# A change to a kernel

A Trainium2 kernel in raw Bass. Each change is traced through the code before it is run; then its result is given, and at the end why.

## The inputs

From the reference program:

~~~python
kernel_name = 'mk_seq_postln_d1_jaxref_r8_7ab0b0'
_drawn_inputs = setup_inputs
def setup_inputs(seed: int=0):
    np.random.seed(seed)
    _w = jnp.asarray
    def _L0_attn_setup():
        import jax, jax.numpy as jnp
        import numpy as np
        import math
        HIDDEN = 128
        HEADS = 16
        HEAD = HIDDEN // HEADS
        B, N = (2, 256)
        NEG_INF = -10000.0
        key = jax.random.key(seed)
        k1, k2, k3, k4, k5 = jax.random.split(key, 5)
        s = 1.0 / math.sqrt(HIDDEN)
        return {'encodings': jax.random.normal(k1, (B, N, HIDDEN), dtype=jnp.float32), 'attn_w': jax.random.uniform(k2, (3 * HIDDEN, HIDDEN), minval=-s, maxval=s, dtype=jnp.float32), 'attn_b': jax.random.uniform(k3, (3 * HIDDEN,), minval=-s, maxval=s, dtype=jnp.float32), 'out_w': jax.random.uniform(k4, (HIDDEN, HIDDEN), minval=-s, maxval=s, dtype=jnp.float32), 'out_b': jax.random.uniform(k5, (HIDDEN,), minval=-s, maxval=s, dtype=jnp.float32)}
    _L0_attn_in = _L0_attn_setup()
    def _L0_ffn_setup():
        import jax, jax.numpy as jnp
        import numpy as np
        INT8_MAX = 127.0
        def _absmax_scale(x, axes):
            amax = jnp.max(jnp.abs(x), axis=axes, keepdims=True)
            return jnp.maximum(amax, 1e-12) / INT8_MAX
        key = jax.random.key(seed)
        k1, k2 = jax.random.split(key)
        lhs = jax.random.normal(k1, (4, 1024, 128), dtype=jnp.float32)
        rhs = jax.random.normal(k2, (128, 128), dtype=jnp.float32)
        return {'lhs': lhs, 'rhs': rhs}
    _L0_ffn_in = _L0_ffn_setup()
    _d = {'L0_attn_encodings': _L0_attn_in['encodings'], 'L0_attn_attn_w': _L0_attn_in['attn_w'], 'L0_attn_attn_b': _L0_attn_in['attn_b'], 'L0_attn_out_w': _L0_attn_in['out_w'], 'L0_attn_out_b': _L0_attn_in['out_b'], 'L0_ffn_rhs': _L0_ffn_in['rhs']}
    _x0 = _d['L0_attn_encodings']
    _d['L0_attn_encodings'] = jax.random.normal(jax.random.fold_in(jax.random.key(seed), 1), (16, 256, 128), dtype=_x0.dtype)
    del _x0
    return _d
def setup_inputs(seed=0):
    import zlib
    import numpy as np
    out = dict(_drawn_inputs(seed))
    spreads = {}
    factors = {}
    for name, (base, spread) in spreads.items():
        noise = np.random.default_rng([zlib.crc32(name.encode()), seed]).standard_normal(out[name].shape)
        drawn = base * np.exp(spread * noise) if base else spread * noise
        out[name] = jnp.asarray(drawn.astype(out[name].dtype))
    for name, factor in factors.items():
        out[name] = (out[name] * factor).astype(out[name].dtype)
    return out
~~~

## The kernel

This version passes the check below. Parts that the changes do not touch are left out, as marked.

~~~python
import concourse.bass as bass
from concourse import mybir
from contextlib import ExitStack
F32 = mybir.dt.float32
BF16 = mybir.dt.bfloat16
ACT = mybir.ActivationFunctionType
ALU = mybir.AluOpType
AX = mybir.AxisListType
NBATCH, TOK, DIM = 16, 256, 128
HEADS, HD = 16, 8
PAIRS = HEADS // 2
TILES = TOK // 128
KB = 64
PARTS = 3
Q_PART = (1, 0, 0, 2, 1, 0)
K_PART = (0, 0, 1, 0, 1, 2)
PART_SLOTS = (2, 1, 0, 0, 0, 0, 1, 2)
RUNS = ((1, 0), (4, 5))
assert all(PART_SLOTS[RUNS[w][r // 3] + r % 3] == part[r] for w, part in enumerate((Q_PART, K_PART)) for r in range(6))
NPROD = len(Q_PART)
ROWS = HD * NPROD
SHIFT_ROW = 124
DEPTH = SHIFT_ROW + 4
WARM = 10
QK_RING, XT_RING, RING = 4, 4, 3
SCALE = float(HD) ** -0.5
MASKED = -1e30
MAGIC = 12582912.0
INT8_MAX = 127.0
EPS = 1e-5
UNITS = [(b * KB, 4 * g + o, n) for g in range(2)
         for b, n in ((0, 2), (1, 2), (2, 4), (3, 4)) for o in range(0, 4, n)]
NU = len(UNITS)
LEAD = 10
PV_GROUPS = [(0, 1), (2, 3), (4,), (5,), (6, 7), (8, 9), (10,), (11,)]
NPV = len(PV_GROUPS)
PV_OF_UNIT = {u: n for n, us in enumerate(PV_GROUPS) for u in us}
ACT_BANKS, DVE_BANKS = 4, 3
ACT_EXTRAS = {1: [("v", 1)], 6: [("q", 4)], 7: [("k", 4)], 8: [("heads", -1)], 11: [("zq", -2)]}
DVE_EXTRAS = {2: [("ffn", -3)], 4: [("shift", 1)], 5: [("pv", -1)], 11: [("out", -1)]}
def real(b):
    return 0 <= b < NBATCH
def every_phase():
    return range(-4, NBATCH + 3)
def phases(phase, before={}):
    for b in every_phase():
        if b in before:
            before[b]()
        phase(b)
def max_unit(b, u):
    ahead, unit = divmod(u + LEAD, NU)
    return b + 1 + ahead, unit
def ring_places(unit_of, extras):
    names = []
    for b in every_phase():
        for u in range(NU):
            names.append(unit_of(b, u))
            names += [(what, b + ahead) for what, ahead in extras.get(u, ())]
    return {name: place for place, name in enumerate(n for n in names if real(n[1]))}
ACT_AT = ring_places(lambda b, u: ("exp", b, u), ACT_EXTRAS)
DVE_AT = ring_places(lambda b, u: ("max", *max_unit(b, u)), DVE_EXTRAS)
def build_program(nc, x, xt, wqkv_t, bqkv, wo_t, bo, rhs_t, out):
    ctx = ExitStack()
    with ctx:
        def sb(name, shape, dt=F32):
            return ctx.enter_context(nc.sbuf_tensor(name, shape, dt))
        def ps(name, shape, dt=F32):
            return ctx.enter_context(nc.psum_tensor(name, shape, dt))
        def sem(name):
            return ctx.enter_context(nc.semaphore(name))
        wqkv = sb("wqkv", [128, 3, DIM])
        wo = sb("wo", [128, DIM])
        bias = sb("bias", [128, 3])
        bo_all = sb("bo_all", [128, DIM])
        bo_sum = sb("bo_sum", [128, DIM])
# ... lines 76 to 92 left out
        xt_in = [sb(f"xt_in{i}", [128, TOK]) for i in range(XT_RING)]
# ... lines 94 to 103 left out
        shift = sb("shift", [128, 2, 32], BF16)
# ... lines 105 to 107 left out
        heads = sb("heads", [128, TILES, DIM])
# ... lines 109 to 112 left out
        zq = sb("zq", [128, TILES, DIM])
        zq_t = sb("zq_t", [128, TOK], BF16)
        zscale = sb("zscale", [128, 3, TILES])
        ffn = sb("ffn", [128, TILES, DIM])
# ... lines 117 to 121 left out
        image = [[nc.dram_tensor(f"image{w}{i}", (128, NPROD, TOK), BF16, kind="Internal").ap()
                  for i in range(QK_RING)] for w in "qk"]
        act_bank = [ps(f"act_bank{i}", [128, 512]) for i in range(ACT_BANKS)]
# ... lines 125 to 138 left out
        xt_loaded = [sem(f"xt_loaded{i}") for i in range(XT_RING)]
# ... lines 140 to 143 left out
        act_filled = sem("act_filled")
        act_emptied = sem("act_emptied")
        dve_filled = sem("dve_filled")
        dve_emptied = sem("dve_emptied")
        per = {}
        def signal(name, n=1):
            s = sem(name)
            per[name] = n
            return name, s
# ... lines 153 to 155 left out
        shift_made = signal("shift_made", 2)
# ... lines 157 to 168 left out
        def wait(eng, sig, b, n=None):
            if real(b):
                eng.wait_ge(sig[1], per[sig[0]] * b + (per[sig[0]] if n is None else n))
        def wait_ring(eng, sems, b, each, n=1):
            if real(b):
                eng.wait_ge(sems[b % len(sems)], 16 * (each * (b // len(sems)) + n))
        def wait_place(eng, semaphore, at, name):
            if real(name[1]):
                eng.wait_ge(semaphore, at[name] + 1)
        def tiles_of(bank, u):
            key, _, n = UNITS[u]
            e = TOK - key
            return bank[:, 0:n * e].rearrange("k (p q) -> k p q", q=e)
        POOL_FIRST = 14
        POOL_ROWS = POOL_FIRST + 2 * (QK_RING - 2)
        POOL_SETUP = POOL_ROWS + 3 * RING
        DVE_SETUP = 10
        block = ctx.enter_context(nc.Block())
        @block.sync
        def _(sp):
            sp.dma_start(xt_in[0][:, :], xt[0]).then_inc(xt_loaded[0], 16)
            sp.dma_start(wqkv[:, :, :], wqkv_t).then_inc(w_in, 16)
            sp.dma_start(bias[:, :], bqkv).then_inc(bias_in, 16)
            sp.dma_start(wo[:, :], wo_t).then_inc(wo_in, 16)
            sp.dma_start(bo_all[:, :], bo.rearrange("(a n) -> a n", a=1).to_broadcast([128, DIM])).then_inc(wo_in, 16)
            sp.dma_start(rhst[:, :], rhs_t).then_inc(rhs_in, 16)
            sp.dma_start(xt_in[1][:, :], xt[1]).then_inc(xt_loaded[1], 16)
            def load_xt(b):
                if not real(b) or b < 2:
                    return
                wait_place(sp, act_emptied, ACT_AT, ("v", b - XT_RING))
                sp.dma_start(xt_in[b % XT_RING][:, :], xt[b]).then_inc(xt_loaded[b % XT_RING], 16)
            def load_x(b):
                if not real(b):
                    return
                wait(sp, xb_made, b - RING)
                sp.dma_start(x_in[b % RING][:, :, :],
                             x[b].rearrange("(t p) d -> p t d", p=128)).then_inc(x_loaded[b % RING], 16)
            def write_image(b, half):
                if not real(b):
                    return
                wait(sp, qk_split, b, 3 + half)
                if half == 0:
                    wait_ring(sp, qk_loaded, b - QK_RING, 4, 4)
                for w in range(2):
                    at = RUNS[w][half]
                    sp.dma_start(image[w][b % QK_RING][:, 3 * half:3 * half + 3, :],
                                 qk_parts[b % 2][:, at:at + 3, :]).then_inc(image_written[b % QK_RING], 16)
            def read_image(b):
                if not real(b):
                    return
                wait_ring(sp, image_written, b, 4, 4)
                wait_place(sp, act_filled, ACT_AT, ("exp", b - QK_RING, NU - 1))
                slot = b % QK_RING
                for s in range(2):
                    rows = slice(s * ROWS, (s + 1) * ROWS)
                    q = image[0][slot].rearrange("(p s i) r q -> s (i r) p q", s=2, i=HD)
                    k = image[1][slot].rearrange("(p s i) r q -> s (i r) p q", s=2, i=HD)
                    sp.dma_start(q_move[slot][rows, :, :], q[s]).then_inc(qk_loaded[slot], 16)
                    sp.dma_start(k_stat[slot][rows, :, s, :], k[s]).then_inc(qk_loaded[slot], 16)
            def load_shift(b):
                if not real(b):
                    return
                wait_place(sp, dve_emptied, DVE_AT, ("shift", b))
                wait_place(sp, act_filled, ACT_AT, ("exp", b - QK_RING, NU - 1))
                for part in range(2):
                    row = SHIFT_ROW + 2 * part
                    sp.dma_start(q_move[b % QK_RING][row:row + 2, :, :].rearrange("s p (c q) -> s (p c) q", q=32),
                                 shift[:, part, :]).then_inc(shift_loaded, 16)
            def store(b):
                if not real(b):
                    return
                wait(sp, o_made, b)
                sp.dma_start(out[b].rearrange("(t p) d -> p t d", p=128), o[:, :, :]).then_inc(stored, 16)
            def set_shift_rows(slots):
                for i in slots:
                    sp.dma_start(k_stat[i][SHIFT_ROW:DEPTH, :, :, :],
                                 shift_on[SHIFT_ROW:DEPTH, :, :].unsqueeze(1).to_broadcast([4, PAIRS, 2, TOK])).then_inc(ones_loaded, 16)
            def first_rows_stand():
                sp.wait_ge(rows_set, 1)
                sp.wait_ge(pool_setup, 1)
            def next_rows_stand():
                sp.wait_ge(rows_set, 2)
                sp.wait_ge(pool_setup, POOL_FIRST)
                set_shift_rows((0, 1))
            def last_rows_stand():
                sp.wait_ge(pool_setup, POOL_ROWS)
                set_shift_rows(range(2, QK_RING))
            def phase(b):
                write_image(b + 3, 1)
                load_x(b)
                read_image(b + 3)
                load_xt(b + 5)
                load_shift(b + 1)
                write_image(b + 4, 0)
                store(b - 3)
# ... lines 265 to 267 left out
        def _(pool):
            done = [0]
            def step(ins):
                done[0] += 1
                ins.then_inc(pool_setup, 1)
                pool.wait_ge(pool_setup, done[0])
# ... lines 274 to 287 left out
            for row in (SHIFT_ROW, SHIFT_ROW + 2):
                step(pool.affine_select(out=shift_on[:, :, :], in_=shift_on[:, :, :], compare_op=ALU.not_equal, fill=1.0,
                                        base=-row, pattern=[[-1, 2], [0, TOK]], channel_multiplier=1))
            step(pool.memset(q_move[1][:, :, :].bitcast(F32), 0.0))
            assert done[0] == POOL_FIRST, done[0]
            def last_rows():
                for i in range(2, QK_RING):
                    step(pool.memset(q_move[i][:, :, :].bitcast(F32), 0.0))
                    step(pool.memset(k_stat[i][:, :, :, :].bitcast(F32), 0.0))
                assert done[0] == POOL_ROWS, done[0]
            def rest_of_setup():
                for i in range(RING):
                    step(pool.memset(v_stat[i][:, :, :, :], 0.0))
                for i in range(RING):
                    step(pool.memset(v_stat[i][0:64, :, :, HD:HD + 1], 1.0))
                    step(pool.memset(v_stat[i][64:128, :, :, 16 + HD:16 + HD + 1], 1.0))
                assert done[0] == POOL_SETUP, done[0]
            def split(b, last):
                if not real(b) or b == 0:
                    return
                first, second, third = part[b % 2]
                if not last:
                    wait_place(pool, act_emptied, ACT_AT, ("k", b))
                    wait(pool, qk_split, b - 1)
                    pool.tensor_tensor(qk_rest[:, :, :], qk_f[:, :, :], first,
                                       ALU.subtract).then_inc(qk_split[1], 1)
                    pool.tensor_copy(first_again[b % 2], first).then_inc(qk_split[1], 1)
                else:
                    wait(pool, qk_split, b, 3)
                    pool.tensor_tensor(third, qk_rest[:, :, :], second,
                                       ALU.subtract).then_inc(qk_split[1], 1)
            def add_bias(b):
                if not real(b):
                    return
                wait_ring(pool, x_loaded, b, 1)
                wait_place(pool, dve_emptied, DVE_AT, ("out", b - 1))
                pool.tensor_tensor(xb[:, :, :], x_in[b % RING][:, :, :],
                                   bo_sum[:, :].unsqueeze(1).to_broadcast([128, TILES, DIM]),
                                   ALU.add).then_inc(xb_made[1], 1)
            def norm_factors(b, n, have, made):
                if not real(b):
                    return
                t, m = rstd[n], moments[n]
                wait(pool, have, b)
                pool.tensor_scalar(t[:, 0, :], m[:, :, 1], EPS, 1.0, ALU.add, ALU.mult).then_inc(made[1], 1)
                wait(pool, made, b, 1)
                pool.tensor_tensor(t[:, 0, :], t[:, 0, :], minus_half[:, :], ALU.pow).then_inc(made[1], 1)
                wait(pool, made, b, 2)
                pool.tensor_tensor(t[:, 1, :], m[:, :, 0], t[:, 0, :], ALU.mult).then_inc(made[1], 1)
                wait(pool, made, b, 3)
                pool.tensor_scalar(t[:, 1, :], t[:, 1, :], -1.0, 0.0, ALU.mult, ALU.add).then_inc(made[1], 1)
            def add_residual(b):
                if not real(b):
                    return
                wait_place(pool, dve_emptied, DVE_AT, ("ffn", b))
                wait(pool, o_made, b - 1)
                pool.tensor_tensor(r[:, :, :], ffn[:, :, :], z[b % RING][:, :, :], ALU.add).then_inc(r_made[1], 1)
            def sum_stands():
                pool.wait_ge(dve_setup, DVE_SETUP)
            def phase(b):
                norm_factors(b - 2, 0, y_stats, rstd_made)
                add_bias(b - 1)
                add_residual(b - 3)
                norm_factors(b - 3, 1, r_stats, rstd2_made)
                split(b + 4, False)
                split(b + 4, True)
            phases(phase, {-3: last_rows, -1: rest_of_setup, 1: sum_stands})
        @block.scalar
        def _(act):
            def exponentials(b, u):
                if not real(b):
                    return
                key, p0, n = UNITS[u]
                cols = n * (TOK - key)
                at = ACT_AT["exp", b, u]
                wait(act, pv_done, b - 1, PV_OF_UNIT[u] + 1)
                act.wait_ge(act_filled, at + 1)
                act.activation(probs[u][:, 0:cols], act_bank[at % ACT_BANKS][:, 0:cols], ACT.Exp,
                               scale=SCALE).then_inc(act_emptied, 1)
            def qk_from_psum(b, w):
                if not real(b):
                    return
                at = ACT_AT["qk"[w], b]
                if w == 0:
                    wait(act, qk_split, b - 1, 1)
                    wait_ring(act, image_written, b - 2, 4, 4)
                act.wait_ge(act_filled, at + 1)
                src = act_bank[at % ACT_BANKS][:, 0:TOK]
                first, whole = part[b % 2][0][:, w, :], qk_f[:, w, :]
                if w == 1:
                    src = src.rearrange("c (b k) -> c b k", b=4)
                    first, whole = (d.rearrange("c (k b) -> c b k", b=4) for d in (first, whole))
                act.activation(first, src, ACT.Identity, bias=bias[:, w:w + 1])
                act.activation(whole, src, ACT.Identity, bias=bias[:, w:w + 1]).then_inc(act_emptied, 1)
            def v_from_psum(b):
                if not real(b):
                    return
                at = ACT_AT["v", b]
                if b == 0:
                    act.wait_ge(pool_setup, POOL_SETUP)
                wait(act, pv_done, b - RING)
                act.wait_ge(act_filled, at + 1)
                for s in range(2):
                    half = slice(64 * s, 64 * s + 64)
                    src = act_bank[at % ACT_BANKS][half, 0:TOK].rearrange("k (b p i) -> k b p i", b=4, i=HD)
                    last = act.activation(v_stat[b % RING][half, :, :, 16 * s:16 * s + HD], src, ACT.Copy)
                last.then_inc(act_emptied, 1)
            def pv_from_psum(b):
                if not real(b):
                    return
                wait(act, pv_done, b)
                wait_place(act, dve_filled, DVE_AT, ("pv", b - 1))
                act.activation(heads_t[:, :, :], pv_bank[:, :, :], ACT.Copy).then_inc(pv_out[1], 1)
            def heads_from_psum(b):
                if not real(b):
                    return
                at = ACT_AT["heads", b]
                wait_place(act, dve_filled, DVE_AT, ("out", b - 1))
                act.wait_ge(act_filled, at + 1)
                act.activation(heads_d[:, :], act_bank[at % ACT_BANKS][:, 0:TOK], ACT.Copy).then_inc(act_emptied, 1)
            def norm1(b):
                if not real(b):
                    return
                wait(act, rstd_made, b)
                wait_place(act, dve_emptied, DVE_AT, ("ffn", b - RING))
                for t in range(TILES):
                    act.activation(z[b % RING][:, t, :], y[:, t, :], ACT.Identity, bias=rstd[0][:, 1, t:t + 1],
                                   scale=rstd[0][:, 0, t:t + 1]).then_inc(z_made[1], 1)
            def round_z(b):
                if not real(b):
                    return
                wait(act, zscale_made, b)
                wait_place(act, act_filled, ACT_AT, ("zq", b - 1))
                for t in range(TILES):
                    act.activation(zq[:, t, :], z[b % RING][:, t, :], ACT.Copy, bias=MAGIC,
                                   scale=zscale[:, 2, t:t + 1]).then_inc(zq_made[1], 1)
            def zq_from_psum(b):
                if not real(b):
                    return
                at = ACT_AT["zq", b]
                wait_place(act, dve_filled, DVE_AT, ("ffn", b - 1))
                act.wait_ge(act_filled, at + 1)
                act.activation(zq_t[:, :], act_bank[at % ACT_BANKS][:, 0:TOK], ACT.Copy,
                               bias=-MAGIC).then_inc(act_emptied, 1)
            def norm2(b):
                if not real(b):
                    return
                wait(act, rstd2_made, b)
                if real(b - 1):
                    act.wait_ge(stored, 16 * b)
                for t in range(TILES):
                    act.activation(o[:, t, :], r[:, t, :], ACT.Identity, bias=rstd[1][:, 1, t:t + 1],
                                   scale=rstd[1][:, 0, t:t + 1]).then_inc(o_made[1], 1)
            act.wait_ge(warm_zeroed, 1)
            act.activation(table_taken[:, :], warm[:, 0:1], ACT.Exp).then_inc(warmed, 1)
            act.wait_ge(bias_in, 16)
            def phase(b):
                for u in range(NU):
                    exponentials(b, u)
                    if u == 1:
                        v_from_psum(b + 1)
                    if u == 3:
                        pv_from_psum(b - 1)
                    if u == 4:
                        norm1(b - 2)
                    if u == 6:
                        qk_from_psum(b + 4, 0)
                    if u == 7:
                        qk_from_psum(b + 4, 1)
                    if u == 8:
                        heads_from_psum(b - 1)
                    if u == 9:
                        round_z(b - 2)
                    if u == 10:
                        norm2(b - 3)
                    if u == 11:
                        zq_from_psum(b - 2)
            phases(phase)
        @block.vector
        def _(dve):
            def step(ins, n):
                ins.then_inc(dve_setup, 1)
                dve.wait_ge(dve_setup, n)
            dve.memset(warm[:, :].bitcast(F32), 0.0).then_inc(warm_zeroed, 1)
            for i in range(2):
                dve.memset(k_stat[i][:, :, :, :].bitcast(F32), 0.0).then_inc(rows_set, 1)
            dve.memset(part_max[:, :, :], MASKED).then_inc(rows_set, 1)
            dve.wait_ge(rows_set, 3)
            def rhs_scales():
                dve.wait_ge(pool_setup, 10)
                dve.wait_ge(bias_in, 16)
                step(dve.tensor_scalar(bv_all[:, :], ones[:, :], bias[:, 2:3], None, ALU.mult), 1)
                dve.wait_ge(rhs_in, 16)
                step(dve.tensor_reduce(rcol[:, 0:1], rhst[:, :], op=ALU.max, axis=AX.X, apply_absolute_value=True), 2)
                step(dve.tensor_scalar(rcol[:, 1:2], rcol[:, 0:1], 1e-12, 1.0 / INT8_MAX, ALU.max, ALU.mult), 3)
                step(dve.reciprocal(rcol[:, 2:3], rcol[:, 1:2]), 4)
            def set_up():
                step(dve.tensor_scalar(rhs_int[:, :], rhst[:, :], rcol[:, 2:3], MAGIC, ALU.mult, ALU.add), 5)
                step(dve.tensor_scalar(rhs_tq[:, :], rhs_int[:, :], MAGIC, None, ALU.subtract), 6)
                step(dve.tensor_scalar(rhs_diag[:, :], ident[:, :], rcol[:, 1:2], None, ALU.mult), 7)
                dve.wait_ge(pe_setup, 2)
                dve.wait_ge(wo_in, 32)
                step(dve.tensor_tensor(bo_sum[:, :], pv_bank[:, 0, 0:DIM], bo_all[:, :], ALU.add), 8)
                step(dve.tensor_copy(rhs_scale[:, :], pv_bank[:, 0, DIM:2 * DIM]), 9)
                dve.wait_ge(pe_setup, 3)
                dve.tensor_copy(rhs_q[:, :], pv_bank[:, 1, 0:64].bitcast(BF16)).then_inc(dve_setup, 1)
            def maxima(b, u):
                if not real(b):
                    return
                key, p0, n = UNITS[u]
                blk = key // KB
                at = DVE_AT["max", b, u]
                o32 = part_max[:, blk, :].rearrange("k (p c) -> k p c", c=8)[:, p0:p0 + n, 2 * blk:8]
                if u == 0:
                    wait(dve, max_joined, b - 1)
                dve.wait_ge(dve_filled, at + 1)
                dve.tensor_reduce(o32, dve_bank[at % DVE_BANKS][:, 0:n * (TOK - key)].rearrange("k (c q) -> k c q", q=32),
                                  op=ALU.max, axis=AX.X, apply_transpose=True).then_inc(dve_emptied, 1)
            def join_maxima(b):
                if not real(b):
                    return
                wait_place(dve, dve_emptied, DVE_AT, ("max", b, NU - 1))
                wait_place(dve, dve_filled, DVE_AT, ("shift", b - 1))
                dve.tensor_reduce(key_max[:, :], part_max[:, :, :].rearrange("k b c -> k c b"),
                                  op=ALU.max, axis=AX.X).then_inc(max_joined[1], 1)
            def second_part(b):
                if real(b):
                    wait(dve, qk_split, b, 2)
                    dve.tensor_copy(part[b % 2][1], qk_rest[:, :, :]).then_inc(qk_split[1], 1)
            def make_shift(b, step):
                if not real(b):
                    return
                at = DVE_AT["shift", b]
                turned = dve_bank[at % DVE_BANKS]
                if step == 0:
                    dve.wait_ge(dve_filled, at + 1)
                    dve.tensor_reduce(turned[:, 64:96], turned[:, 0:64].rearrange("c (w q) -> c q w", w=2),
                                      op=ALU.max, axis=AX.X, negate=True).then_inc(shift_made[1], 1)
                elif step == 1:
                    wait(dve, shift_made, b, 1)
                    if b > 0:
                        dve.wait_ge(shift_loaded, 32 * b)
                    dve.tensor_copy(shift[:, 0, :], turned[:, 64:96]).then_inc(shift_made[1], 1)
                else:
                    wait(dve, shift_made, b, 2)
                    dve.tensor_tensor(shift[:, 1, :], turned[:, 64:96], shift[:, 0, :],
                                      ALU.subtract).then_inc(dve_emptied, 1)
            def normalise(b, step):
                if not real(b):
                    return
                at = DVE_AT["pv", b]
                cols = dve_bank[at % DVE_BANKS][:, :].rearrange("q (h c) -> q h c", c=16)
                if step == 0:
                    dve.wait_ge(dve_filled, at + 1)
                    dve.reciprocal(rden[:, :], cols[:, :, HD]).then_inc(rden_made[1], 1)
                else:
                    wait(dve, rden_made, b)
                    wait_place(dve, act_filled, ACT_AT, ("heads", b - 1))
                    dve.tensor_tensor(heads[:, :, :].rearrange("q t (h i) -> q (t h) i", i=HD), cols[:, :, 0:HD],
                                      rden[:, :].unsqueeze(2).to_broadcast([128, 32, HD]),
                                      ALU.mult).then_inc(dve_emptied, 1)
            def first_sum(b, step):
                if not real(b):
                    return
                at = DVE_AT["out", b]
                if step == 0:
                    dve.wait_ge(dve_filled, at + 1)
                    wait(dve, xb_made, b)
                    wait(dve, z_made, b - 1)
                    dve.tensor_tensor(y[:, :, :], dve_bank[at % DVE_BANKS][:, 0:TOK].rearrange("q (t d) -> q t d", t=TILES),
                                      xb[:, :, :], ALU.add).then_inc(dve_emptied, 1)
                elif step == 1:
                    dve.wait_ge(dve_emptied, at + 1)
                    for t in range(TILES):
                        dve.bn_stats(stats[0][:, t, :], y[:, t, :]).then_inc(y_stats[1], 1)
                else:
                    wait(dve, y_stats, b, 2)
                    wait(dve, rstd_made, b - 1)
                    for t in range(TILES):
                        dve.bn_aggr(moments[0][:, t, :], stats[0][:, t, :]).then_inc(y_stats[1], 1)
            def scales(b, step):
                if not real(b):
                    return
                if step == 0:
                    wait(dve, z_made, b)
                    wait(dve, zq_made, b - 1)
                    wait_place(dve, dve_emptied, DVE_AT, ("ffn", b - 1))
                    dve.tensor_reduce(zscale[:, 0, :], z[b % RING][:, :, :], op=ALU.max, axis=AX.X,
                                      apply_absolute_value=True).then_inc(zscale_made[1], 1)
                elif step == 1:
                    wait(dve, zscale_made, b, 1)
                    dve.tensor_scalar(zscale[:, 1, :], zscale[:, 0, :], 1e-12, 1.0 / INT8_MAX, ALU.max,
                                      ALU.mult).then_inc(zscale_made[1], 1)
                else:
                    wait(dve, zscale_made, b, 2)
                    dve.reciprocal(zscale[:, 2, :], zscale[:, 1, :]).then_inc(zscale_made[1], 1)
            def scale_ffn(b):
                if not real(b):
                    return
                at = DVE_AT["ffn", b]
                dve.wait_ge(dve_filled, at + 1)
                wait(dve, r_made, b - 1)
                for t in range(TILES):
                    last = dve.scalar_tensor_tensor(out=ffn[:, t, :], in0=dve_bank[at % DVE_BANKS][:, t * DIM:(t + 1) * DIM],
                                                    scalar=zscale[:, 1, t:t + 1], in1=rhs_scale[:, :],
                                                    op0=ALU.mult, op1=ALU.mult)
                last.then_inc(dve_emptied, 1)
            def second_stats(b, step):
                if not real(b):
                    return
                if step == 0:
                    wait(dve, r_made, b)
                    for t in range(TILES):
                        dve.bn_stats(stats[1][:, t, :], r[:, t, :]).then_inc(r_stats[1], 1)
                else:
                    wait(dve, r_stats, b, 2)
                    wait(dve, rstd2_made, b - 1)
                    for t in range(TILES):
                        dve.bn_aggr(moments[1][:, t, :], stats[1][:, t, :]).then_inc(r_stats[1], 1)
            def phase(b):
                for u in range(NU):
                    maxima(*max_unit(b, u))
                    if u == 0:
                        first_sum(b - 2, 2)
                    if u == 1:
                        join_maxima(b + 1)
                    if u == 2:
                        scale_ffn(b - 3)
                    if u == 4:
                        make_shift(b + 1, 0)
                        second_stats(b - 3, 0)
                        make_shift(b + 1, 1)
                        second_stats(b - 3, 1)
                        make_shift(b + 1, 2)
                    if u == 5:
                        normalise(b - 1, 0)
                        scales(b - 2, 0)
                        normalise(b - 1, 1)
                    if u == 6:
                        scales(b - 2, 1)
                    if u == 7:
                        scales(b - 2, 2)
                    if u == 10 and b > -4:
                        second_part(b + 4)
                    if u == 11:
                        first_sum(b - 1, 0)
                        first_sum(b - 1, 1)
            rhs_scales()
            wait_place(dve, act_emptied, ACT_AT, ("k", 0))
            dve.tensor_tensor(qk_rest[:, :, :], qk_f[:, :, :], part[0][0],
                              ALU.subtract).then_inc(qk_split[1], 1)
            dve.tensor_copy(first_again[0], part[0][0]).then_inc(qk_split[1], 1)
            second_part(0)
            wait(dve, qk_split, 0, 3)
            dve.tensor_tensor(part[0][2], qk_rest[:, :, :], part[0][1],
                              ALU.subtract).then_inc(qk_split[1], 1)
            set_up()
            phases(phase)
        @block.tensor
        def _(pe):
            def act_ring(name):
                at = ACT_AT[name]
                if at >= ACT_BANKS:
                    pe.wait_ge(act_emptied, at + 1 - ACT_BANKS)
                return act_bank[at % ACT_BANKS]
            def dve_ring(name):
                at = DVE_AT[name]
                if at >= DVE_BANKS:
                    pe.wait_ge(dve_emptied, at + 1 - DVE_BANKS)
                return dve_bank[at % DVE_BANKS]
            def scores(b, u, bank, rows):
                key, p0, n = UNITS[u]
                tiles = tiles_of(bank, u)
                for j in range(n):
                    keys = k_stat[b % QK_RING][0:rows, p0 + j, :, :].rearrange("r s (k b) -> r (s k) b", b=4)[:, :, key // KB]
                    pe.matmul(tiles[:, j, :], keys, q_move[b % QK_RING][0:rows, p0 + j, key:TOK],
                              start=(j == 0), stop=False, skip_group_check=True)
                return pe.matmul(tiles[:, :, 0:KB], identb[:, :],
                                 causal[:, :].unsqueeze(1).to_broadcast([128, n, KB]), start=False,
                                 stop=True, skip_group_check=True)
            def scores_for_max(b, u):
                if not real(b):
                    return
                if u == 0:
                    wait_ring(pe, qk_loaded, b, 4, 4)
                scores(b, u, dve_ring(("max", b, u)), SHIFT_ROW).then_inc(dve_filled, 1)
            def scores_for_exp(b, u):
                if not real(b):
                    return
                if u == 0:
                    if b == 0:
                        pe.wait_ge(ones_loaded, 16 * QK_RING)
                    pe.wait_ge(shift_loaded, 32 * (b + 1))
                scores(b, u, act_ring(("exp", b, u)), DEPTH).then_inc(act_filled, 1)
            def pv(b, n):
                if not real(b):
                    return
                us = PV_GROUPS[n]
                if n == 0:
                    wait(pe, pv_out, b - 1)
                    wait_place(pe, act_emptied, ACT_AT, ("v", b))
                wait_place(pe, act_emptied, ACT_AT, ("exp", b, us[-1]))
                for u in us:
                    key, p0, m = UNITS[u]
                    g = p0 // 4
                    for j in range(m):
                        col = 32 * (p0 + j - 4 * g)
                        last = pe.matmul(pv_bank[col:col + 32, g, key:TOK], v_stat[b % RING][:, key // KB, p0 + j, :],
                                         tiles_of(probs[u], u)[:, j, :], start=(n == 0), stop=(key == 3 * KB),
                                         skip_group_check=True)
                last.then_inc(pv_done[1], 1)
            def turn_maxima(b):
                if not real(b):
                    return
                wait(pe, max_joined, b)
                bank = dve_ring(("shift", b))
                for s in range(2):
                    last = pe.matmul(bank[64 * s:64 * s + 64, 0:64], key_max[:, :], ident[:, 64 * s:64 * s + 64],
                                     start=True, stop=True)
                last.then_inc(dve_filled, 1)
            def project_qk(b, w):
                if not real(b):
                    return
                if w == 0:
                    wait_ring(pe, xt_loaded, b, 1)
                bank = act_ring(("qk"[w], b))
                pe.matmul(bank[:, 0:TOK], wqkv[:, w, :], xt_in[b % XT_RING][:, :],
                          start=True, stop=True).then_inc(act_filled, 1)
            def project_v(b):
                if not real(b):
                    return
                bank = act_ring(("v", b))
                for blk in range(4):
                    for s in range(2):
                        last = pe.matmul(bank[64 * s:64 * s + 64, blk * 64:(blk + 1) * 64],
                                         xt_in[b % XT_RING][:, blk * KB:(blk + 1) * KB],
                                         wqkv[:, 2, :].rearrange("c (p s i) -> c s p i", s=2, i=HD)[:, s],
                                         start=(blk == 0), stop=True, skip_group_check=True)
                last.then_inc(act_filled, 1)
            def turn_pv(b):
                if not real(b):
                    return
                wait(pe, pv_out, b)
                bank = dve_ring(("pv", b))
                for t in range(TILES):
                    for g in range(2):
                        c = (2 * t + g) * 128
                        last = pe.transpose(bank[:, c:c + 128], heads_t[:, g, t * 128:(t + 1) * 128], ident[:, :])
                last.then_inc(dve_filled, 1)
            def turn_heads(b):
                if not real(b):
                    return
                wait_place(pe, dve_emptied, DVE_AT, ("pv", b))
                bank = act_ring(("heads", b))
                for t in range(TILES):
                    last = pe.transpose(bank[:, t * 128:(t + 1) * 128], heads[:, t, :], ident[:, :])
                last.then_inc(act_filled, 1)
            def project_out(b):
                if not real(b):
                    return
                wait_place(pe, act_emptied, ACT_AT, ("heads", b))
                bank = dve_ring(("out", b))
                for t in range(TILES):
                    last = pe.matmul(bank[:, t * DIM:(t + 1) * DIM], heads_d[:, t * 128:(t + 1) * 128], wo[:, :],
                                     start=(t == 0), stop=True, skip_group_check=True)
                last.then_inc(dve_filled, 1)
            def turn_zq(b):
                if not real(b):
                    return
                wait(pe, zq_made, b)
                bank = act_ring(("zq", b))
                for t in range(TILES):
                    last = pe.transpose(bank[:, t * 128:(t + 1) * 128], zq[:, t, :], ident[:, :])
                last.then_inc(act_filled, 1)
            def feed_forward(b):
                if not real(b):
                    return
                wait_place(pe, act_emptied, ACT_AT, ("zq", b))
                bank = dve_ring(("ffn", b))
                for t in range(TILES):
                    last = pe.matmul(bank[:, t * DIM:(t + 1) * DIM], zq_t[:, t * 128:(t + 1) * 128], rhs_q[:, :],
                                     start=(t == 0), stop=True, skip_group_check=True)
                last.then_inc(dve_filled, 1)
            def setup():
                pe.wait_ge(wo_in, 32)
                pe.wait_ge(dve_setup, 7)
                pe.matmul(pv_bank[:, 0, 0:DIM], bv_all[:, :], wo[:, :], start=True, stop=True).then_inc(pe_setup, 1)
                pe.matmul(pv_bank[:, 0, DIM:2 * DIM], ones[:, :], rhs_diag[:, :], start=True, stop=True).then_inc(pe_setup, 1)
                pe.wait_ge(dve_setup, 9)
                pe.transpose(pv_bank[:, 1, 0:64].bitcast(BF16), rhs_tq[:, :], identb[:, :]).then_inc(pe_setup, 1)
                pe.wait_ge(dve_setup, 10)
            def warm_up(n):
                pe.wait_ge(warm_zeroed, 1)
                for _ in range(n):
                    last = pe.matmul(pv_bank[:, :, :], warm[:, 0:128], warm[:, :], start=True, stop=True)
                last.then_inc(warmed, 1)
            def phase(b):
                for u in range(NU):
                    scores_for_max(*max_unit(b, u))
                    scores_for_exp(b, u)
                    if b == -1 or (b == -2 and u >= NU - LEAD):
                        warm_up(1)
                    if u == 0:
                        pv(b - 1, 5)
                    if u == 1:
                        pv(b - 1, 6)
                        project_v(b + 1)
                    if u == 2:
                        pv(b - 1, 7)
                        feed_forward(b - 3)
                    if u == 4:
                        turn_maxima(b + 1)
                    if u == 5:
                        turn_pv(b - 1)
                        pv(b, 0)
                    if u == 6:
                        pv(b, 1)
                        project_qk(b + 4, 0)
                    if u == 7:
                        pv(b, 2)
                        project_qk(b + 4, 1)
                    if u == 8:
                        turn_heads(b - 1)
                    if u == 9:
                        pv(b, 3)
                    if u == 10:
                        pv(b, 4)
                    if u == 11:
                        project_out(b - 1)
                        turn_zq(b - 2)
            def setup_and_warm_up():
                setup()
                warm_up(WARM)
            pe.wait_ge(w_in, 16)
            phases(phase, {-2: setup_and_warm_up})
def kernel(L0_attn_encodings, L0_attn_attn_w, L0_attn_attn_b, L0_attn_out_w, L0_attn_out_b, L0_ffn_rhs):
    import numpy as np
# ... lines 825 to 839 left out
    args = [nc.dram_tensor(n, a.shape, mybir.dt.from_np(a.dtype), kind="ExternalInput").ap() for n, a in arrays.items()]
    out = nc.dram_tensor("out_dram", (NBATCH, TOK, DIM), F32, kind="ExternalOutput").ap()
# ... lines 842 to 845 left out
~~~

## The check

Each version is built for the chip and then run in the instruction-level simulator with its race detector on. The run must end, and the outputs must be finite and agree with the reference within bounds. A version can fail by a data race, a semaphore race, a deadlock, NaN or inf, wrong values, a read of memory that it has not written, or a refusal by the build. The simulator fills memory that was never written with NaN and refuses most reads of bytes that still belong to an earlier tile. The race detector takes semaphore waits and drains, with what follows from them, as order. Queue order serves between TensorE's matmuls and transposes, except in the row-tile case below; on another engine it does not order a compute instruction's write after an earlier compute instruction's read, whatever the distance. It also counts as data races, when nothing orders them, two engines on one PSUM bank and 32-partition quadrant, reads included; two matmuls from different row tiles of one tiling mode into one bank and quadrant; and two Pool instructions in which different Q7 cores both read or both write the same 16 partitions, the cores being counted from each operand's start partition. A wait on an engine's compute instruction covers its earlier compute instructions. Most reads of SBUF or PSUM bytes last written under another tensor's name are refused, padding included.

## Change 1, to the kernel above

~~~diff
--- before.py
+++ after.py
@@ -32,12 +32,13 @@
          for b, n in ((0, 2), (1, 2), (2, 4), (3, 4)) for o in range(0, 4, n)]
 NU = len(UNITS)
 LEAD = 10
-PV_GROUPS = [(0, 1), (2, 3), (4,), (5,), (6, 7), (8, 9), (10,), (11,)]
+PV_GROUPS = [(u, u + 1) for u in range(0, NU, 2)]
 NPV = len(PV_GROUPS)
 PV_OF_UNIT = {u: n for n, us in enumerate(PV_GROUPS) for u in us}
 ACT_BANKS, DVE_BANKS = 4, 3
-ACT_EXTRAS = {1: [("v", 1)], 6: [("q", 4)], 7: [("k", 4)], 8: [("heads", -1)], 11: [("zq", -2)]}
-DVE_EXTRAS = {2: [("ffn", -3)], 4: [("shift", 1)], 5: [("pv", -1)], 11: [("out", -1)]}
+ACT_EXTRAS = {1: [("v", 1)], 7: [("qk", 4)], 9: [("heads", -1)], 11: [("zq", -2)]}
+ACT_EMPTIED = {1: [("v", 1)], 8: [("qk", 4)], 9: [("heads", -1)], 11: [("zq", -2)]}
+DVE_EXTRAS = {3: [("ffn", -3)], 5: [("shift", 1), ("pv", -1)], 11: [("out", -1)]}
 def real(b):
     return 0 <= b < NBATCH
 def every_phase():
@@ -58,6 +59,8 @@
             names += [(what, b + ahead) for what, ahead in extras.get(u, ())]
     return {name: place for place, name in enumerate(n for n in names if real(n[1]))}
 ACT_AT = ring_places(lambda b, u: ("exp", b, u), ACT_EXTRAS)
+ACT_DONE = ring_places(lambda b, u: ("exp", b, u), ACT_EMPTIED)
+ACT_FREE = [max(ACT_DONE[name] for name in list(ACT_AT)[:n + 1]) for n in range(len(ACT_AT))]
 DVE_AT = ring_places(lambda b, u: ("max", *max_unit(b, u)), DVE_EXTRAS)
 def build_program(nc, x, xt, wqkv_t, bqkv, wo_t, bo, rhs_t, out):
     ctx = ExitStack()
@@ -196,7 +199,7 @@
             def load_xt(b):
                 if not real(b) or b < 2:
                     return
-                wait_place(sp, act_emptied, ACT_AT, ("v", b - XT_RING))
+                wait_place(sp, act_emptied, ACT_DONE, ("v", b - XT_RING))
                 sp.dma_start(xt_in[b % XT_RING][:, :], xt[b]).then_inc(xt_loaded[b % XT_RING], 16)
             def load_x(b):
                 if not real(b):
@@ -307,7 +310,7 @@
                     return
                 first, second, third = part[b % 2]
                 if not last:
-                    wait_place(pool, act_emptied, ACT_AT, ("k", b))
+                    wait_place(pool, act_emptied, ACT_DONE, ("qk", b))
                     wait(pool, qk_split, b - 1)
                     pool.tensor_tensor(qk_rest[:, :, :], qk_f[:, :, :], first,
                                        ALU.subtract).then_inc(qk_split[1], 1)
@@ -367,18 +370,20 @@
             def qk_from_psum(b, w):
                 if not real(b):
                     return
-                at = ACT_AT["qk"[w], b]
+                at = ACT_AT["qk", b]
                 if w == 0:
                     wait(act, qk_split, b - 1, 1)
                     wait_ring(act, image_written, b - 2, 4, 4)
-                act.wait_ge(act_filled, at + 1)
-                src = act_bank[at % ACT_BANKS][:, 0:TOK]
+                    act.wait_ge(act_filled, at + 1)
+                src = act_bank[at % ACT_BANKS][:, w * TOK:(w + 1) * TOK]
                 first, whole = part[b % 2][0][:, w, :], qk_f[:, w, :]
                 if w == 1:
                     src = src.rearrange("c (b k) -> c b k", b=4)
                     first, whole = (d.rearrange("c (k b) -> c b k", b=4) for d in (first, whole))
                 act.activation(first, src, ACT.Identity, bias=bias[:, w:w + 1])
-                act.activation(whole, src, ACT.Identity, bias=bias[:, w:w + 1]).then_inc(act_emptied, 1)
+                last = act.activation(whole, src, ACT.Identity, bias=bias[:, w:w + 1])
+                if w == 1:
+                    last.then_inc(act_emptied, 1)
             def v_from_psum(b):
                 if not real(b):
                     return
@@ -446,22 +451,21 @@
                     exponentials(b, u)
                     if u == 1:
                         v_from_psum(b + 1)
-                    if u == 3:
+                    if u == 4:
                         pv_from_psum(b - 1)
-                    if u == 4:
+                    if u == 5:
                         norm1(b - 2)
-                    if u == 6:
+                    if u == 7:
                         qk_from_psum(b + 4, 0)
-                    if u == 7:
+                    if u == 8:
                         qk_from_psum(b + 4, 1)
-                    if u == 8:
+                    if u == 9:
                         heads_from_psum(b - 1)
-                    if u == 9:
+                    if u == 10:
                         round_z(b - 2)
-                    if u == 10:
-                        norm2(b - 3)
                     if u == 11:
                         zq_from_psum(b - 2)
+                        norm2(b - 3)
             phases(phase)
         @block.vector
         def _(dve):
@@ -611,21 +615,21 @@
                         first_sum(b - 2, 2)
                     if u == 1:
                         join_maxima(b + 1)
-                    if u == 2:
+                    if u == 3:
                         scale_ffn(b - 3)
-                    if u == 4:
+                    if u == 5:
                         make_shift(b + 1, 0)
+                        normalise(b - 1, 0)
+                        make_shift(b + 1, 1)
+                        normalise(b - 1, 1)
+                        make_shift(b + 1, 2)
+                    if u == 6:
+                        scales(b - 2, 0)
                         second_stats(b - 3, 0)
-                        make_shift(b + 1, 1)
+                    if u == 7:
+                        scales(b - 2, 1)
                         second_stats(b - 3, 1)
-                        make_shift(b + 1, 2)
-                    if u == 5:
-                        normalise(b - 1, 0)
-                        scales(b - 2, 0)
-                        normalise(b - 1, 1)
-                    if u == 6:
-                        scales(b - 2, 1)
-                    if u == 7:
+                    if u == 8:
                         scales(b - 2, 2)
                     if u == 10 and b > -4:
                         second_part(b + 4)
@@ -633,7 +637,7 @@
                         first_sum(b - 1, 0)
                         first_sum(b - 1, 1)
             rhs_scales()
-            wait_place(dve, act_emptied, ACT_AT, ("k", 0))
+            wait_place(dve, act_emptied, ACT_DONE, ("qk", 0))
             dve.tensor_tensor(qk_rest[:, :, :], qk_f[:, :, :], part[0][0],
                               ALU.subtract).then_inc(qk_split[1], 1)
             dve.tensor_copy(first_again[0], part[0][0]).then_inc(qk_split[1], 1)
@@ -648,7 +652,7 @@
             def act_ring(name):
                 at = ACT_AT[name]
                 if at >= ACT_BANKS:
-                    pe.wait_ge(act_emptied, at + 1 - ACT_BANKS)
+                    pe.wait_ge(act_emptied, ACT_FREE[at - ACT_BANKS] + 1)
                 return act_bank[at % ACT_BANKS]
             def dve_ring(name):
                 at = DVE_AT[name]
@@ -685,8 +689,8 @@
                 us = PV_GROUPS[n]
                 if n == 0:
                     wait(pe, pv_out, b - 1)
-                    wait_place(pe, act_emptied, ACT_AT, ("v", b))
-                wait_place(pe, act_emptied, ACT_AT, ("exp", b, us[-1]))
+                    wait_place(pe, act_emptied, ACT_DONE, ("v", b))
+                wait_place(pe, act_emptied, ACT_DONE, ("exp", b, us[-1]))
                 for u in us:
                     key, p0, m = UNITS[u]
                     g = p0 // 4
@@ -705,14 +709,15 @@
                     last = pe.matmul(bank[64 * s:64 * s + 64, 0:64], key_max[:, :], ident[:, 64 * s:64 * s + 64],
                                      start=True, stop=True)
                 last.then_inc(dve_filled, 1)
-            def project_qk(b, w):
-                if not real(b):
-                    return
-                if w == 0:
-                    wait_ring(pe, xt_loaded, b, 1)
-                bank = act_ring(("qk"[w], b))
-                pe.matmul(bank[:, 0:TOK], wqkv[:, w, :], xt_in[b % XT_RING][:, :],
-                          start=True, stop=True).then_inc(act_filled, 1)
+            def project_qk(b):
+                if not real(b):
+                    return
+                wait_ring(pe, xt_loaded, b, 1)
+                bank = act_ring(("qk", b))
+                for w in range(2):
+                    last = pe.matmul(bank[:, w * TOK:(w + 1) * TOK], wqkv[:, w, :], xt_in[b % XT_RING][:, :],
+                                     start=(w == 0), stop=True, skip_group_check=True)
+                last.then_inc(act_filled, 1)
             def project_v(b):
                 if not real(b):
                     return
@@ -745,7 +750,7 @@
             def project_out(b):
                 if not real(b):
                     return
-                wait_place(pe, act_emptied, ACT_AT, ("heads", b))
+                wait_place(pe, act_emptied, ACT_DONE, ("heads", b))
                 bank = dve_ring(("out", b))
                 for t in range(TILES):
                     last = pe.matmul(bank[:, t * DIM:(t + 1) * DIM], heads_d[:, t * 128:(t + 1) * 128], wo[:, :],
@@ -762,7 +767,7 @@
             def feed_forward(b):
                 if not real(b):
                     return
-                wait_place(pe, act_emptied, ACT_AT, ("zq", b))
+                wait_place(pe, act_emptied, ACT_DONE, ("zq", b))
                 bank = dve_ring(("ffn", b))
                 for t in range(TILES):
                     last = pe.matmul(bank[:, t * DIM:(t + 1) * DIM], zq_t[:, t * 128:(t + 1) * 128], rhs_q[:, :],
@@ -787,32 +792,24 @@
                     scores_for_exp(b, u)
                     if b == -1 or (b == -2 and u >= NU - LEAD):
                         warm_up(1)
-                    if u == 0:
+                    if u == 1:
+                        pv(b - 1, 4)
+                        project_v(b + 1)
+                    if u == 3:
                         pv(b - 1, 5)
-                    if u == 1:
-                        pv(b - 1, 6)
-                        project_v(b + 1)
-                    if u == 2:
-                        pv(b - 1, 7)
                         feed_forward(b - 3)
-                    if u == 4:
+                    if u == 5:
                         turn_maxima(b + 1)
-                    if u == 5:
                         turn_pv(b - 1)
                         pv(b, 0)
-                    if u == 6:
+                    if u == 7:
                         pv(b, 1)
-                        project_qk(b + 4, 0)
-                    if u == 7:
+                        project_qk(b + 4)
+                    if u == 9:
                         pv(b, 2)
-                        project_qk(b + 4, 1)
-                    if u == 8:
                         turn_heads(b - 1)
-                    if u == 9:
+                    if u == 11:
                         pv(b, 3)
-                    if u == 10:
-                        pv(b, 4)
-                    if u == 11:
                         project_out(b - 1)
                         turn_zq(b - 2)
             def setup_and_warm_up():
~~~

### Trace

1. The diff, in order.
   - `PV_GROUPS` becomes six pairs; `pv_done` then counts 6 per batch.
   - `ACT_EXTRAS` merges q and k into `("qk", 4)` at unit 7 and moves heads to 9. `ACT_EMPTIED`, `ACT_DONE` and `ACT_FREE` are new.
   - `DVE_EXTRAS` puts ffn at 3, and shift then pv at 5.
   - `load_xt`, Pool `split`, the DVE setup, `pv`, `project_out` and `feed_forward` wait by `ACT_DONE`; `act_ring` waits by `ACT_FREE`.
   - `qk_from_psum` reads two halves of one bank, with one `act_emptied` increment at w=1.
   - The ACT phase shifts its calls by a unit, with `norm2` after `zq_from_psum`.
   - The DVE phase interleaves `make_shift` with `normalise` at unit 5 and moves `scales` and `second_stats`.
   - `project_qk` writes both halves of one bank; the PE phase is regrouped.

2. PV pairs. `UNITS` holds six units per g: keys 0,0,64,64,128,192. The new groups are (0,1),(2,3),(4,5),(6,7),(8,9),(10,11). `start=(n == 0)` still covers units 0 and 1, which are g=0, all four column quadrants. `pv_bank[:, g, key:TOK]` for g=1 shares the 2 KiB bank, so its cleared bits make unit 6 overwrite. Unit 5 in group 2 waits for exp 5. Exponentials (b,11) need `pv_done` 6b, and `pv(b-1, 5)` is issued at PE unit 3, before that. `warm_up` still ends before the first `pv(0, 0)` on the same queue. This part holds.

3. Merged qk bank. Two matmuls of 256 fp32 columns fill 512 columns, exactly one bank. The first has `start=True` and clears the bank's bits; the second writes columns 256 to 511 with bits clear, so it overwrites. By the Trainium skill's PSUM page, that is the sound idiom for disjoint columns. ACT waits `act_filled >= at + 1` only at w=0, and the increment sits on the last matmul. PE matmuls complete in order, so both halves stand. ACT at w=1 comes after exp 8, later on the same engine.

4. Do ACT places match the real order of increments? Fill order near there: exp7, qk, exp8, exp9, heads, exp10. ACT empties exp7, exp8 (unit 8's `exponentials` runs before w=1), qk, exp9, heads. `ACT_EMPTIED` lists qk at 8 after exp8, which matches. `ACT_FREE[n]` is the maximum of the done places up to n. The exp10 tile takes the qk bank four places on and waits for qk's done place, one above exp8's. PE has by then filled exp8, so ACT can reach it. For exp9 no wait depends on a tile PE has not issued. v, heads and zq keep matching positions: `zq_from_psum` follows exp 11.

5. Does the pool or ACT chain close a cycle? `norm1` at ACT 5 needs `rstd_made` from Pool, fed by DVE unit 0. `scales` at DVE 6, 7, 8 feeds `round_z` at ACT 10, then `turn_zq` at PE 11, then `zq_from_psum`. `norm2` needs `r_stats`, made at DVE 6 and 7 from `r_made`, which follows ffn at DVE 3. `turn_pv` at PE 5 needs `pv_out`, made at ACT 4 from `pv(b-1, 5)` at PE 3. No cycle appears.

6. DVE ring at unit 5. The extras give shift(b+1) a place s and pv(b-1) place s+1. The DVE order is now:
   `make_shift(b + 1, 0)`, `normalise(b - 1, 0)`, `make_shift(b + 1, 1)`, `normalise(b - 1, 1)`, `make_shift(b + 1, 2)`.
   Of these only `normalise` step 1 and `make_shift` step 2 increment `dve_emptied`, in that order. No DVE counterpart of `ACT_DONE` exists. Is the place of shift still what its waiters assume?

7. By hand. Real maxima begin at phase -2, unit 2: 10 places (0 to 9). Phase -1 adds 12 maxima and shift(0): 23 in all. Phase 0 adds 12 and shift(1): 36. In those phases pv is not real, so shift's increment is the only one at unit 5 besides the maximum, and the count agrees. Phase 1: six maxima take 36 to 41, shift(2) is 42, pv(0) is 43. After the unit-5 maximum, `dve_emptied` is 42. `normalise(0, 1)` makes it 43. `make_shift(2, 2)` makes it 44.

8. Who waits for 43? `load_shift(2)`, at SP phase 1: `wait_place(sp, dve_emptied, DVE_AT, ("shift", b))` is `wait_ge(dve_emptied, 43)`. It then issues the DMA of `shift[:, 0, :]` and of `shift[:, 1, :]`. Part 0 is safe: step 1 comes before the incrementing `normalise` on DVE, and a wait covers earlier instructions. Part 1 is written by step 2, whose `tensor_tensor` to `shift[:, 1, :]` gives the 44th increment. Nothing orders that write before the DMA read.

9. Could another wait on SP close it? The second wait is `act_filled` for ("exp", -2, 11), not real at b=2, and later an old batch's exp. `read_image` and `load_xt` wait on image writes and ACT places, none tied to step 2 of this shift. DVE's wait for `shift_loaded` sits in step 1 and concerns the preceding batch. The gap stays open.

10. A second waiter. Place 45, max(3,5), uses bank 45 % 3 = 0, the same as shift(2)'s 42 % 3 = 0. `dve_ring` waits `dve_emptied >= 45 + 1 - 3 = 43`, also met by `normalise`. PE may then write that bank while step 2 reads `turned[:, 64:96]`: a PSUM race as well. For pv(0), `turn_heads` waits 44, which includes both, so that is sound. Last such trip: phase 14, shift(15) with pv(13), the same; at phases 15 and 16 shift is not real.

11. Other moves on DVE: `scales(b-2, 0)` at 6 waits `z_made`, `zq_made` and ffn(b-3), emptied at 3. `second_stats` waits its own semaphores between steps. These close. The increments of `dve_emptied` all come from one engine in order, so no semaphore race arises.

12. Weighing. The run should reach phase 1 without deadlock. There the shift place is off by one from phase 1 to 14, on every schedule, since the needed order is simply absent. The unordered pair is the DMA read of `shift[:, 1, :]` against the DVE write, with the PE write of the shift's bank beside it. Stale shift parts could alter values only slightly; the detector's report is the expected first failure: a data race.

Verdict before the run: it fails with a data race (chance of passing: 3 in 100).

### Result

The version failed with a data race.

~~~text
PsumBankConflict: PSUM bank conflict (core 0): PE WRITE(dve_bank0) and the earlier DVE READ(dve_bank0) both use PSUM bank 4, partitions 0-31, and nothing orders them: the earlier instruction is DVE instruction #76 and engine PE is only synchronized with DVE instructions through #75.
Prior Instruction I-2150 : DVE TensorTensor wait:S[shift_made]>=6 out=[dt.bfloat16@shift_set+32:[[64, 128], [1, 32]]] in=[dt.float32@dve_bank0_set+64:[[512, 128], [1, 32]], dt.bfloat16@shift_set:[[64, 128], [1, 32]]] op=AluOpType.subtract  update:S[dve_emptied]++1
Current Instruction I-3623 :  PE Matmult wait:S[dve_emptied]>=43 out=[dt.float32@dve_bank0_set:[[512, 128], [1, 64]]] in=[dt.bfloat16@q_move3_set+192:[[2048, 124], [1, 64]], dt.bfloat16@k_stat3_set+3:[[4096, 124], [4, 128]]] start_tensor_calc=True stop_tensor_calc=False tile_size=(128, 128) tile_position=(0, 0) 
~~~

## Trying a fix

Step 10 found this pair, with step 7's count: shift(2) holds place 42, bank 0. I-3623 waits `dve_emptied` >= 43, which `normalise(0, 1)` (#75) supplies; I-2150, at `shift_made` >= 6, is #76, still reading. Restoring place order in the DVE phase also cures step 8's `load_shift`.

~~~diff
--- before.py
+++ after.py
@@ -622,6 +622,6 @@
                         normalise(b - 1, 0)
                         make_shift(b + 1, 1)
+                        make_shift(b + 1, 2)
                         normalise(b - 1, 1)
-                        make_shift(b + 1, 2)
                     if u == 6:
                         scales(b - 2, 0)
~~~

`make_shift` step 2 now gives increment 43 and `normalise` step 1 gives 44, matching places 42 and 43, so the waits of `load_shift` and `dve_ring` cover both accesses to the shift data. `turn_heads` still waits for 44. No new wait is added: step 2 needs only `shift_made` from step 1 just before it, so no cycle arises. The remaining risk is a fault that the first one hid in the regrouped ACT and PE phases; the recount of their places finds none. Chance of passing: 90 in 100.

The patched version passed the check.

The run confirms that the reversed order was the fault and that nothing else fails the check; the patched version was not run on a chip. The patch cures it, giving up only the second `normalise` step between the last two shift steps. A DVE table of done places, like `ACT_DONE`, was another place to mend. That `load_shift` is cured follows from the code, since no run reported that pair.

## Why change 1 failed

The deciding rule is in the code: a counted wait covers a tile's last use only if its count takes in the increment given after that use. `DVE_AT[name] + 1` is sure to do so only while the increments come in place order; `ACT_DONE` serves where they do not. Before the change `make_shift` gave its increment at unit 4 and `normalise` at unit 5, as the places had it. That a bank shared by PE and DVE is a conflict comes from the message and the Trainium skill's PSUM page. A chip would be open to harm too: that page gives `PSUM_COLLISION` and wrong reads for an overlap, and `load_shift` could also store a stale second part (not run).

The trace in hindsight. The verdict was right, and steps 6, 7 and 10 decided it. One side remark of step 10 is false if it is meant for the bank race: its "Last such trip: phase 14". In phase 14 no maximum after unit 5 is real, so the tile three places after shift(15) is ffn(12), filled in phase 15. PE has by then passed `turn_heads(13)`, whose wait for the pv(13) place covers both increments. The bank race ends with phase 13; only the DMA pair of step 8 stays open in phase 14. Step 12 ranked that DMA read first and the PE write beside it; the message reports the PE write. Step 12's "could alter values only slightly" is a guess. The patched version keeps the merged qk bank, `ACT_DONE`, `ACT_FREE` and the six PV pairs, so in the simulator the doubts of steps 2 to 5 and 11 are settled.

To carry over. When a change moves consumers of ring tiles that share one counting semaphore, list the increments in issue order beside the place table and check every counted wait where they differ.
